# A change to a kernel

A Trainium2 kernel in raw Bass. Each change is traced through the code before it is run; then its result is given, and at the end why.

## The inputs

From the reference program:

~~~python
kernel_name = 'mk_xattn_seq_d1_seqx_r4_1e631f'
~~~

The reference program's inputs, by name, type and shape:

~~~text
x: float32 [32, 256, 256]
ctx_768: float32 [32, 256, 192]
L0_xattn_ln1_g: float32 [256]
L0_xattn_ln1_b: float32 [256]
L0_xattn_ln2_g: float32 [256]
L0_xattn_ln2_b: float32 [256]
L0_xattn_ln3_g: float32 [256]
L0_xattn_ln3_b: float32 [256]
L0_xattn_sa_wq: float32 [256, 1024]
L0_xattn_sa_wk: float32 [256, 1024]
L0_xattn_sa_wv: float32 [256, 1024]
L0_xattn_sa_wo: float32 [1024, 256]
L0_xattn_sa_bo: float32 [256]
L0_xattn_ca_wq: float32 [256, 1024]
L0_xattn_ca_wk: float32 [192, 1024]
L0_xattn_ca_wv: float32 [192, 1024]
L0_xattn_ca_wo: float32 [1024, 256]
L0_xattn_ca_bo: float32 [256]
L0_xattn_ff_w1: float32 [256, 2048]
L0_xattn_ff_b1: float32 [2048]
L0_xattn_ff_w2: float32 [1024, 256]
L0_xattn_ff_b2: float32 [256]
~~~

## The kernel

This version passes the check below. Parts that the changes do not touch are left out, as marked.

~~~python
from contextlib import ExitStack
import concourse.bass as bass
from concourse import mybir
F32 = mybir.dt.float32
F32R = mybir.dt.float32r
ALU = mybir.AluOpType
ACT = mybir.ActivationFunctionType
AX_X = mybir.AxisListType.X
P = 128
D = 256
DK = D // P
S = 256
IT = S // P
H = 16
DH = 64
DA = H * DH
PAIRS = H // 2
HALF = PAIRS // 2
EPS = 1e-5
SCALE = DH ** -0.5
DFF = 4 * D
FT = DFF // P
# ... lines 23 to 51 stand in the diff
    if m >= lag:
        return (t, m - lag) if "cur" in parts else None
    return (t - 1, m - lag + PAIRS) if "prv" in parts else None
def batch_of(t, part):
    return t - 1 if part == "prv" else t if part == "cur" else t + 1
def at_least(eng, sem, value):
    if not (isinstance(value, int) and value <= 0):
        eng.wait_ge(sem, value)
def over_batches(eng, batches, iteration, unroll=1):
    iteration(-1, FILL, 1)
    iteration(0, START, 0)
    with eng.Fori(1, batches - unroll, unroll) as t:
        for i in range(unroll):
            iteration(t + i if i else t, STEADY, (1 + i) % 2)
    iteration(batches - 1, LAST, 1)
    iteration(batches, DRAIN, 0)
def block_kernel(nc, x, ctx, ln1_g, ln1_b, ln2_g, ln2_b, ln3_g, ln3_b, sa_wq, sa_wk, sa_wv, sa_wo, sa_bo,
                 ca_wq, ca_wk, ca_wv, ca_wo, ca_bo, ff_w1, ff_b1, ff_w2, ff_b2, out):
    B = x.shape[0]
    DC = ctx.shape[2]
    stack = ExitStack()
    with stack:
        def sb(name, shape, dt=F32):
            return stack.enter_context(nc.sbuf_tensor(name, shape, dt))
        def psum(name, shape):
            return stack.enter_context(nc.psum_tensor(name, shape, F32))
        def sem(name):
            return stack.enter_context(nc.semaphore(name))
        x_sa = nc.dram_tensor("x_sa_dram", (B, S, D), F32).ap()
# ... lines 81 to 88 stand in the diff
        ln_gb = sb("ln_gb", [P, 3, 2, DK])
        b1_col = sb("b1_col", [P, 2 * FT])
        out_bias = sb("out_bias", [P, 3, D])
        ident = sb("ident", [P, P])
        neg_half = sb("neg_half", [P, IT])
        eps = sb("eps", [P, IT])
        x_ln = sb("x_ln", [P, IT, D])
        x_n = sb("x_n", [P, IT, D])
        ctx_in = sb("ctx_in", [P, IT, DK * P])
        x_res = sb("x_res", [P, IT, D])
        x_rb = sb("x_rb", [P, IT, D])
        x_out = sb("x_out", [P, IT, D])
        bn = sb("bn", [P, IT, 6])
        mean_var = sb("mean_var", [P, IT, 2])
        var_eps = sb("var_eps", [P, IT])
        rstd = sb("rstd", [P, IT])
        hT_full = sb("hT_full", [P, 2, DK, S])
        hT_hi = sb("hT_hi", [P, 2, DK, S], F32R)
        hT_lo = sb("hT_lo", [P, 2, DK, S], F32R)
        qk_hi = sb("qk_hi", [P, PAIRS, 2, S], F32R)
        qk_lo = sb("qk_lo", [P, PAIRS, 2, S], F32R)
        v_hl = sb("v_hl", [P, IT, H, 2 * DH], F32R)
        probs = sb("probs", [P, 2, 2 * IT, S])
        neg_max = sb("neg_max", [P, 2, 2 * IT])
        row_sum = sb("row_sum", [P, 2, 2 * IT])
        row_inv = sb("row_inv", [P, 2, 2 * IT])
        pT_hi = sb("pT_hi", [P, 2, 2, 2 * S], F32R)
        pT_lo = sb("pT_lo", [P, 2, 2, 2 * S], F32R)
        o_lo = sb("o_lo", [DH, 2 * S])
        o_sum = sb("o_sum", [P, 2, S])
        a_hi = sb("a_hi", [P, PAIRS, S], F32R)
        a_lo = sb("a_lo", [P, PAIRS, S], F32R)
        gate = sb("gate", [P, 2, S])
        hid = sb("hid", [P, 2, S])
        const_ready = sem("const_ready")
        ident_zero = sem("ident_zero")
        param_ld = sem("param_ld")
        stage_ld = [sem("stage_ld0"), sem("stage_ld1")]
        w_hi_done = sem("w_hi_done")
        w_done = sem("w_done")
        class NormSemaphores:
            def __init__(self, name):
# ... lines 131 to 139 left out
                self.x_hi = sem(f"{name}_x_hi")
                self.x_lo = sem(f"{name}_x_lo")
                self.xrb_done = sem(f"{name}_xrb_done")
        class AttentionPass(NormSemaphores):
            def __init__(self, name, norm, x_in, x_to, ctx_rows, weights, w0, before):
                super().__init__(name)
                self.norm, self.x_in, self.x_to, self.weights, self.w0, self.before = norm, x_in, x_to, weights, w0, before
# ... lines 147 to 157 stand in the diff
                self.max_done = sem(f"{name}_max_done")
                self.exp_done = sem(f"{name}_exp_done")
                self.inv_done = sem(f"{name}_inv_done")
                self.norm_done = sem(f"{name}_norm_done")
                self.pt_full = sem(f"{name}_pt_full")
                self.pt_hi = sem(f"{name}_pt_hi")
                self.pt_lo = sem(f"{name}_pt_lo")
                self.o_full = sem(f"{name}_o_full")
                self.o_bot = sem(f"{name}_o_bot")
# ... lines 167 to 173 stand in the diff
                self.x_mid = sem(f"{name}_x_mid")
                self.p_full = sem(f"{name}_p_full")
                self.gate_done = sem(f"{name}_gate_done")
                self.hid_done = sem(f"{name}_hid_done")
                self.u_hi = sem(f"{name}_u_hi")
# ... lines 179 to 182 left out
        ca = AttentionPass("ca", 1, x_sa, x_ca, [P, DC - P], [(ca_wq, SCALE), (ca_wk, 1.0), (ca_wv, 1.0), (ca_wo, 1.0)], 4, sa)
        ff = FeedForwardPass("ff")
        passes = (sa, ca)
        w1_v = ff_w1.rearrange("(k p) n -> p k n", p=P)
        staged = [(w, scale, slot) for ph in passes for slot, (w, scale) in enumerate(ph.weights)]
        staged += [(w1_v[:, 0, :], 1.0, 0), (w1_v[:, 1, :], 1.0, 1), (ff_w2, 1.0, 2)]
        def w_pieces(n):
            w = staged[n][0]
            if w.shape[0] == P:
                return [(w, P, slice(0, WCOLS))]
            if w.shape[0] % P:
                cols = w.shape[1]
                return [(w[0:P, :], P, slice(0, cols)), (w[P:, :], w.shape[0] - P, slice(cols, 2 * cols))]
            return [(w.rearrange("(k p) n -> p k n", p=P), P, slice(0, WCOLS))]
        def tiles(a):
            return a.rearrange("(i p) d -> p i d", p=P)
        def f32(a):
            return a.bitcast(F32)
        block = stack.enter_context(nc.Block())
        @block.sync
        def _(sp):
            def load_weight(n):
                if n >= 2:
                    sp.wait_ge(w_done, n - 1)
                for w, rows, cols in w_pieces(n):
                    dst = w_stage[0:rows, n % 2, cols]
                    if len(w.shape) == 3:
                        dst = dst.rearrange("p (k n) -> p k n", k=w.shape[1])
                    sp.dma_start(dst, w).then_inc(stage_ld[n % 2], 16)
            def attention(ph):
                def iteration(t, parts, _parity):
                    if "nxt" in parts:
                        at_least(sp, ph.ln_done, t + 1)
                        sp.dma_start(x_ln[:], tiles(ph.x_in[t + 1])).then_inc(ph.x_ld, 16)
                        if ph.kv:
                            at_least(sp, ph.x_full, ph.x_units * (t + 1))
                            sp.dma_start(ctx_in[:, :, 0:DC], tiles(ctx[t + 1])).then_inc(ph.ctx_ld, 16)
                    if parts == FILL:
                        for n in range(4):
                            load_weight(ph.w0 + n)
                    if "cur" in parts:
# ... lines 224 to 230 stand in the diff
            for i, (g, b) in enumerate(((ln1_g, ln1_b), (ln2_g, ln2_b), (ln3_g, ln3_b))):
                sp.dma_start(ln_gb[:, i, 0, :], g.rearrange("(k p) -> p k", p=P),
                             allow_slow_non_contiguous=True).then_inc(param_ld, 16)
                sp.dma_start(ln_gb[:, i, 1, :], b.rearrange("(k p) -> p k", p=P),
                             allow_slow_non_contiguous=True).then_inc(param_ld, 16)
            sp.dma_start(b1_col[:], ff_b1.rearrange("(k p) -> p k", p=P),
                             allow_slow_non_contiguous=True).then_inc(param_ld, 16)
            for i, b in enumerate((sa_bo, ca_bo, ff_b2)):
                sp.dma_start(out_bias[:, i, :], b.unsqueeze(0).broadcast_to([P, D])).then_inc(param_ld, 16)
            for ph in passes:
                attention(ph)
            def iteration(t, parts, _parity):
                if "nxt" in parts:
                    at_least(sp, ff.ln_done, t + 1)
                    sp.dma_start(x_ln[:], tiles(x_ca[t + 1])).then_inc(ff.x_ld, 16)
                if parts == FILL:
                    for n in range(8, 11):
                        load_weight(n)
                if "cur" in parts:
                    at_least(sp, ff.xrb_done, t)
                    sp.dma_start(x_res[:], tiles(x_ca[t])).then_inc(ff.res_ld, 16)
                if "prv" in parts:
                    sp.wait_ge(ff.y_done, 2 * t)
                    sp.dma_start(tiles(out[t - 1]), x_out[:]).then_inc(ff.stored, 16)
            over_batches(sp, B, iteration, unroll=2)
            sp.wait_ge(ff.stored, 16 * B)
        @block.tensor
        def _(pe):
            def product(dst, pairs, start=True, stop=True):
                terms = [(a, b) for a_hi_, a_lo_, b_hi_, b_lo_ in pairs
                         for a, b in ((a_hi_, b_hi_), (a_hi_, b_lo_), (a_lo_, b_hi_))]
                for n, (a, b) in enumerate(terms):
                    last = nc.tensor.matmul(dst, a, b, start=start and n == 0, stop=stop and n == len(terms) - 1)
                return last
# ... lines 265 to 271 stand in the diff
                        for n, (q, k) in enumerate(((qk_hi, qk_hi), (qk_hi, qk_lo), (qk_lo, qk_hi))):
                            for hd, part in enumerate((LEFT, RIGHT)):
                                last = nc.tensor.matmul(s_ps[:, m % 2, hd, it * S:(it + 1) * S], q[part, m, 0, rows],
                                                        k[part, m, 1, :], start=n == 0, stop=n == 2)
                    last.then_inc(ph.s_full, 1)
                def transpose_probs(t, m):
                    g = t * PAIRS + m
                    pe.wait_ge(ph.norm_done, g + 1)
                    at_least(pe, ph.pt_lo, g)
                    for hd in range(2):
                        for jt in range(IT):
                            for it in range(IT):
# ... lines 284 to 308 stand in the diff
                        m = unit[1]
# ... lines 310 to 325 stand in the diff
                        k = unit[1]
                        if k == 0:
                            pe.wait_ge(ph.ln_done, b + 1)
                        elif k == DK:
# ... lines 330 to 357 stand in the diff
                attention(ph)
            def hidden(t, m, parity):
                g = t * FT + m
                if m == 0:
                    pe.wait_ge(ff.x_lo, DK * (t + 1))
                at_least(pe, ff.hid_done, g - 3)
                for half in range(2):
                    cols = slice(half * DFF + m * P, half * DFF + (m + 1) * P)
                    last = product(s_ps[:, m % 4 // 2, m % 2, half * S:(half + 1) * S],
                                   [(w_hi[:, k, cols], w_lo[:, k, cols], hT_hi[:, parity, k, :], hT_lo[:, parity, k, :])
                                    for k in range(DK)])
                last.then_inc(ff.p_full, 1)
            def down(b, m):
# ... lines 371 to 377 stand in the diff
                                   start=m == 0, stop=m == FT - 1)
                    if m == FT - 1:
                        last.then_inc(ff.w2_full, 1)
            def iteration(t, parts, parity):
                if parts == START:
                    pe.wait_ge(w_done, len(staged))
                for m in range(FT):
                    if "cur" in parts:
# ... lines 386 to 388 left out
                    if m >= 2 and "cur" in parts:
                        down(t, m - 2)
                    if m == FT - 2 and "nxt" in parts:
                        pe.wait_ge(ff.ln_done, t + 2)
                        for k in range(DK):
                            at_least(pe, ff.x_mid, DK * (t + 1) + k - 1)
                            for it in range(IT):
                                last = nc.tensor.transpose(pt_ps[:, k, it * P:(it + 1) * P],
                                                           x_n[:, it, k * P:(k + 1) * P], ident[:])
                            last.then_inc(ff.x_full, 1)
            over_batches(pe, B, iteration, unroll=2)
        @block.scalar
        def _(act):
            def split_weight(n):
# ... lines 403 to 407 left out
                for i, (_, rows, cols) in enumerate(pieces):
                    op = nc.scalar.activation(w_hi[0:rows, slot, cols], w_stage[0:rows, n % 2, cols], ACT.Copy, scale=scale)
                op.then_inc(w_hi_done, 1)
            def attention(ph):
                def split_probs(t, m):
# ... lines 413 to 420 stand in the diff
                    for r in range(2 * IT):
                        op = nc.scalar.activation(probs[:, m % 2, r, :], s_ps[:, m % 2, r // IT, r % IT * S:(r % IT + 1) * S],
# ... lines 423 to 474 stand in the diff
                attention(ph)
            def gelu(t, m):
                g = t * FT + m
                act.wait_ge(ff.p_full, g + 1)
                at_least(act, ff.hid_done, g - 1)
                nc.scalar.activation(gate[:, m % 2, :], s_ps[:, m % 4 // 2, m % 2, S:2 * S], ACT.Gelu,
                                     bias=b1_col[:, FT + m:FT + m + 1]).then_inc(ff.gate_done, 1)
            def hidden_hi(t, m):
                act.wait_ge(ff.hid_done, t * FT + m + 1)
# ... lines 484 to 490 stand in the diff
                    if "cur" in parts:
                        gelu(t, m)
                        if m:
                            hidden_hi(t, m - 1)
                        if m == FT - 1:
                            hidden_hi(t, m)
                    if m == FT - 2 and "nxt" in parts:
                        for k in range(DK):
                            act.wait_ge(ff.x_full, DK * (t + 1) + k + 1)
                            nc.scalar.activation(hT_hi[:, 1 - parity, k, :], pt_ps[:, k, 0:S], ACT.Identity,
                                                 scale=ln_gb[:, 2, 0, k:k + 1],
                                                 bias=ln_gb[:, 2, 1, k:k + 1]).then_inc(ff.x_hi, 1)
            over_batches(act, B, iteration, unroll=2)
        @block.vector
        def _(dve):
            def split_weight(n):
                dve.wait_ge(w_hi_done, n + 1)
                _, scale, slot = staged[n]
                for _, rows, cols in w_pieces(n):
                    op = nc.vector.scalar_tensor_tensor(w_lo[0:rows, slot, cols], w_stage[0:rows, n % 2, cols], scale,
                                                        f32(w_hi[0:rows, slot, cols]), ALU.mult, ALU.subtract)
                op.then_inc(w_done, 1)
            def norm_statistics(ph, b):
                dve.wait_ge(ph.x_ld, 16 * (b + 1))
                for it in range(IT):
                    op = nc.vector.bn_stats(bn[:, it, :], x_ln[:, it, :])
                op.then_inc(ph.bn_done, 1)
            def norm_moments(ph):
                for it in range(IT):
                    op = nc.vector.bn_aggr(mean_var[:, it, :], bn[:, it, :])
                op.then_inc(ph.stats_done, 1)
            def normalise(ph, b):
                dve.wait_ge(ph.rstd_ready, b + 1)
                for it in range(IT):
                    op = nc.vector.tensor_scalar(x_n[:, it, :], x_ln[:, it, :], mean_var[:, it, 0:1], rstd[:, it:it + 1],
                                                 ALU.subtract, ALU.mult)
                op.then_inc(ph.ln_done, 1)
            def attention(ph):
                def maxima(t, m):
                    dve.wait_ge(ph.s_full, t * PAIRS + m + 1)
                    nc.vector.tensor_reduce(neg_max[:, m % 2, :], s_ps[:, m % 2, :, :].rearrange("p h (i j) -> p (h i) j", j=S),
                                            AX_X, ALU.max, negate=True).then_inc(ph.max_done, 1)
                def invert_sums(t, m):
                    dve.wait_ge(ph.exp_done, t * PAIRS + m + 1)
                    nc.vector.reciprocal(row_inv[:, m % 2, :], row_sum[:, m % 2, :]).then_inc(ph.inv_done, 1)
                def split_probs(t, m):
# ... lines 537 to 599 stand in the diff
                            normalise(ph, t + 1)
# ... lines 601 to 609 stand in the diff
                attention(ph)
            def gated(t, m):
                g = t * FT + m
                dve.wait_ge(ff.gate_done, g + 1)
                at_least(dve, ff.u_lo, g - 1)
                nc.vector.scalar_tensor_tensor(hid[:, m % 2, :], s_ps[:, m % 4 // 2, m % 2, 0:S], b1_col[:, m:m + 1],
                                               gate[:, m % 2, :], ALU.add, ALU.mult).then_inc(ff.hid_done, 1)
            def iteration(t, parts, parity):
                for m in range(FT):
                    if m == 3 and "nxt" in parts:
                        dve.wait_ge(ff.bn_done, t + 2)
                    if "cur" in parts:
                        gated(t, m)
                    if m == 3 and "nxt" in parts:
                        norm_moments(ff)
# ... lines 625 to 631 stand in the diff
                        norm_statistics(ff, t + 1)
                    if m == 4 and "nxt" in parts:
                        normalise(ff, t + 1)
                        if parts == FILL:
                            for n in range(8, 11):
                                split_weight(n)
                    if m == FT - 2 and "nxt" in parts:
                        for k in range(DK):
                            dve.wait_ge(ff.x_hi, DK * (t + 1) + k + 1)
                            nc.vector.tensor_scalar(hT_full[:, 1 - parity, k, :], pt_ps[:, k, 0:S], ln_gb[:, 2, 0, k:k + 1],
                                                    ln_gb[:, 2, 1, k:k + 1], ALU.mult, ALU.add).then_inc(ff.x_mid, 1)
            over_batches(dve, B, iteration, unroll=2)
        @block.gpsimd
        def _(pool):
# ... lines 646 to 648 left out
            nc.gpsimd.memset(ident[:], 0.0).then_inc(ident_zero, 1)
            pool.wait_ge(ident_zero, 1)
            nc.gpsimd.affine_select(out=ident[:], in_=ident[:], compare_op=ALU.not_equal, fill=1.0, base=0,
# ... lines 652 to 654 left out
            def deviation(ph, b):
                pool.wait_ge(ph.stats_done, b + 1)
                nc.gpsimd.tensor_tensor(var_eps[:], mean_var[:, :, 1], eps[:], ALU.add).then_inc(ph.eps_done, 1)
                pool.wait_ge(ph.eps_done, b + 1)
                nc.gpsimd.tensor_tensor(rstd[:], var_eps[:], neg_half[:], ALU.pow).then_inc(ph.rstd_ready, 1)
            def residual(ph, b, bias):
                pool.wait_ge(ph.res_ld, 16 * (b + 1))
                nc.gpsimd.tensor_tensor(x_rb[:], x_res[:], out_bias[:, bias:bias + 1, :].broadcast_to([P, IT, D]),
                                        ALU.add).then_inc(ph.xrb_done, 1)
            def attention(ph):
                def split_heads(t, m, part):
                    g = batch_of(t, part) * PAIRS + m
                    pool.wait_ge(ph.a_hi_done, g + 1)
                    nc.gpsimd.tensor_tensor(a_lo[:, m, :], o_sum[:, m % 2, :], f32(a_hi[:, m, :]), ALU.subtract).then_inc(ph.a_done, 1)
                def normalise(t, m):
                    pool.wait_ge(ph.inv_done, t * PAIRS + m + 1)
                    nc.gpsimd.tensor_tensor(probs[:, m % 2, :, :], probs[:, m % 2, :, :],
# ... lines 672 to 685 stand in the diff
                            if part in parts:
                                split_heads(t, pair, part)
                        if m == 2 and "nxt" in parts:
# ... lines 689 to 698 stand in the diff
                attention(ph)
            def hidden_lo(t, m):
                pool.wait_ge(ff.u_hi, t * FT + m + 1)
                nc.gpsimd.tensor_tensor(a_lo[:, m, :], hid[:, m % 2, :], f32(a_hi[:, m, :]), ALU.subtract).then_inc(ff.u_lo, 1)
            def iteration(t, parts, parity):
                for m in range(FT):
                    if "cur" in parts:
                        hidden_lo(t, m)
                    if m == 2 and "cur" in parts:
                        at_least(pool, ff.y_done, IT * t)
                        residual(ff, t, 2)
                    if m == 3 and "nxt" in parts:
                        deviation(ff, t + 1)
                    if m == FT - 2 and "nxt" in parts:
                        for k in range(DK):
                            pool.wait_ge(ff.x_mid, DK * (t + 1) + k + 1)
                            nc.gpsimd.tensor_tensor(hT_lo[:, 1 - parity, k, :], hT_full[:, 1 - parity, k, :],
                                                    f32(hT_hi[:, 1 - parity, k, :]), ALU.subtract).then_inc(ff.x_lo, 1)
            over_batches(pool, B, iteration, unroll=2)
# ... lines 718 to 736 left out
~~~

## The check

Each version is built for the chip and then run in the instruction-level simulator with its race detector on. The run must end, and the outputs must be finite and agree with the reference within bounds. A version can fail by a data race, a semaphore race, a deadlock, NaN or inf, wrong values, a read of memory that it has not written, or a refusal by the build. The simulator fills memory that was never written with NaN and refuses most reads of bytes that still belong to an earlier tile.

## Change 1, to the kernel above

~~~diff
--- before.py
+++ after.py
@@ -23,29 +23,38 @@
 WCOLS = 2048
 FILL, START, STEADY, LAST, DRAIN = ("nxt",), ("cur", "nxt"), ("prv", "cur", "nxt"), ("prv", "cur"), ("prv",)
 LEFT, RIGHT = slice(0, DH), slice(DH, 2 * DH)
-class Slots:
+class Units:
     def __init__(self, x_units, batches):
-        order = []
-        for m in range(PAIRS):
-            order += [(u, part) for u, part in f1_units(m, x_units)]
-        self.order, self.batches = order, batches
+        self.order = [unit for m in range(PAIRS) for unit in units_of(m, x_units)]
+        self.batches = batches
         self.before_loop = self._size(FILL) + self._size(START)
-        self.total = self.before_loop + (batches - 2) * len(order) + self._size(LAST) + self._size(DRAIN)
+        self.total = self.before_loop + (batches - 2) * len(self.order) + self._size(LAST) + self._size(DRAIN)
+        assert len(self.order) % 2 == 0
     def _size(self, parts):
         return sum(part in parts for _, part in self.order)
+    def _ahead(self, t, parts):
+        if parts in (FILL, START):
+            return self._size(FILL) if parts == START else 0
+        if parts == DRAIN:
+            return self.total - self._size(DRAIN)
+        return self.before_loop
+    def _place(self, unit, parts):
+        return [u for u, part in self.order if part in parts].index(unit)
     def through(self, t, unit, parts):
-        place = 1 + [u for u, part in self.order if part in parts].index(unit)
-        if isinstance(t, int) and t < 1:
-            return place + (self._size(FILL) if t == 0 else 0)
-        if isinstance(t, int) and t == self.batches:
-            return self.total - self._size(DRAIN) + place
-        return (t - 1) * len(self.order) + self.before_loop + place
-def f1_units(m, x_units):
+        n = self._ahead(t, parts) + self._place(unit, parts) + 1
+        return (t - 1) * len(self.order) + n if parts in (STEADY, LAST) else n
+    def ahead(self, t, parts):
+        n = self._ahead(t, parts)
+        return (t - 1) * len(self.order) + n if parts in (STEADY, LAST) else n
+    def bank(self, unit, parts):
+        return (self._ahead(None, parts) + self._place(unit, parts)) % 2
+def units_of(m, x_units):
     early = [(("wo", 0, 0), "prv"), (("wo", 0, 1), "prv"), (("o", 7), "prv"), (("v", 1, 1), "cur"),
              (("wo", 1, 0), "prv"), (("wo", 1, 1), "prv"), (("o", 3), "cur"), (("v", 0, 1), "nxt")][m]
+    qk = (("qk", m + HALF), "cur") if m < HALF else (("qk", m - HALF), "nxt")
     late = [(("o", 5), "prv"), (("o", 6), "prv"), (("v", 1, 0), "cur"), (("o", 0), "cur"),
             (("o", 1), "cur"), (("o", 2), "cur"), (("v", 0, 0), "nxt"), (("o", 4), "cur")][m]
-    return [early, late] + ([(("x", k), "nxt") for k in range(x_units)] if m == 3 else [])
+    return [early, qk, late] + ([(("x", k), "nxt") for k in range(x_units)] if m == 3 else [])
 def heads_split(m):
     return [[(4, "prv")], [(5, "prv")], [(6, "prv"), (7, "prv")], [], [(0, "cur")], [(1, "cur")], [(2, "cur"), (3, "cur")], []][m]
 def pair_behind(t, m, lag, parts):
@@ -81,8 +90,7 @@
         x_ca = nc.dram_tensor("x_ca_dram", (B, S, D), F32).ap()
         s_ps = psum("s_ps", [P, 2, 2, IT * S])
         pt_ps = psum("pt_ps", [P, 2, 2 * S])
-        f0_ps = psum("f0_ps", [P, 2 * S])
-        f1_ps = psum("f1_ps", [P, 2 * S])
+        unit_ps = psum("unit_ps", [P, 2, 2 * S])
         w_hi = sb("w_hi", [P, 4, WCOLS], F32R)
         w_lo = sb("w_lo", [P, 4, WCOLS], F32R)
         w_stage = sb("w_stage", [P, 2, WCOLS])
@@ -147,11 +155,10 @@
                 self.kv = 1 if ctx_rows else 0
                 self.kv_rows = ctx_rows or [P] * DK
                 self.x_units = DK * (2 if ctx_rows else 1)
-                self.slots = Slots(self.x_units, B)
+                self.units = Units(self.x_units, B)
                 self.ctx_ld = sem(f"{name}_ctx_ld")
                 self.qk_full = sem(f"{name}_qk_full")
                 self.qk_hi = sem(f"{name}_qk_hi")
-                self.qk_lo = sem(f"{name}_qk_lo")
                 self.v_full = sem(f"{name}_v_full")
                 self.v_hi = sem(f"{name}_v_hi")
                 self.s_full = sem(f"{name}_s_full")
@@ -167,7 +174,7 @@
                 self.a_hi_done = sem(f"{name}_a_hi_done")
                 self.a_done = sem(f"{name}_a_done")
                 self.wo_full = sem(f"{name}_wo_full")
-                self.f1_done = sem(f"{name}_f1_done")
+                self.unit_done = sem(f"{name}_unit_done")
         class FeedForwardPass(NormSemaphores):
             def __init__(self, name):
                 super().__init__(name)
@@ -224,7 +231,7 @@
                         at_least(sp, ph.xrb_done, t)
                         sp.dma_start(x_res[:], tiles(ph.x_in[t])).then_inc(ph.res_ld, 16)
                     if "prv" in parts:
-                        sp.wait_ge(ph.f1_done, ph.slots.through(t, ("wo", 1, 1), parts))
+                        sp.wait_ge(ph.unit_done, ph.units.through(t, ("wo", 1, 1), parts))
                         sp.dma_start(tiles(ph.x_to[t - 1]), x_out[:]).then_inc(ph.stored, 16)
                 over_batches(sp, B, iteration)
                 sp.wait_ge(ph.stored, 16 * B)
@@ -265,7 +272,6 @@
             def attention(ph):
                 def scores(t, m):
                     g = t * PAIRS + m
-                    pe.wait_ge(ph.qk_lo, g + 1)
                     at_least(pe, ph.exp_done, g - 1)
                     for it in range(IT):
                         rows = slice(it * P, (it + 1) * P)
@@ -284,25 +290,26 @@
                                 last = nc.tensor.transpose(pt_ps[:, hd, jt * S + it * P:jt * S + (it + 1) * P],
                                                            probs[:, m % 2, hd * IT + it, jt * P:(jt + 1) * P], ident[:])
                     last.then_inc(ph.pt_full, 1)
-                def project_qk(b, m):
-                    if isinstance(b, int) and b == 0 and m == 0:
-                        pe.wait_ge(w_done, ph.w0 + 2)
-                    pe.wait_ge(ph.x_lo, ph.x_units * (b + 1))
-                    at_least(pe, ph.qk_lo, b * PAIRS + m)
-                    cols = [slice(k * DA + m * P, k * DA + (m + 1) * P) for k in range(DK)]
-                    product(f0_ps[:, 0:S], [(w_hi[:, 0, cols[k]], w_lo[:, 0, cols[k]], hT_hi[:, 0, k, :], hT_lo[:, 0, k, :])
-                                            for k in range(DK)])
-                    product(f0_ps[:, S:2 * S],
-                            [(w_hi[0:r, 1, cols[k]], w_lo[0:r, 1, cols[k]], hT_hi[0:r, ph.kv, k, :], hT_lo[0:r, ph.kv, k, :])
-                             for k, r in enumerate(ph.kv_rows)]).then_inc(ph.qk_full, 1)
-                def f1_unit(t, parts, unit, part):
+                def run_unit(t, parts, unit, part):
                     b = batch_of(t, part)
-                    at_least(pe, ph.f1_done, ph.slots.through(t, unit, parts) - 1)
-                    if unit[0] == "wo":
+                    bank = unit_ps[:, ph.units.bank(unit, parts), :]
+                    at_least(pe, ph.unit_done, ph.units.through(t, unit, parts) - 2)
+                    if unit[0] == "qk":
+                        m = unit[1]
+                        if parts == FILL and m == 0:
+                            pe.wait_ge(w_done, ph.w0 + 2)
+                        pe.wait_ge(ph.x_lo, ph.x_units * (b + 1))
+                        cols = [slice(k * DA + m * P, k * DA + (m + 1) * P) for k in range(DK)]
+                        product(bank[:, 0:S], [(w_hi[:, 0, cols[k]], w_lo[:, 0, cols[k]], hT_hi[:, 0, k, :], hT_lo[:, 0, k, :])
+                                               for k in range(DK)])
+                        product(bank[:, S:2 * S],
+                                [(w_hi[0:r, 1, cols[k]], w_lo[0:r, 1, cols[k]], hT_hi[0:r, ph.kv, k, :], hT_lo[0:r, ph.kv, k, :])
+                                 for k, r in enumerate(ph.kv_rows)]).then_inc(ph.qk_full, 1)
+                    elif unit[0] == "wo":
                         _, half, it = unit
                         pe.wait_ge(ph.a_done, b * PAIRS + (half + 1) * HALF)
                         rows = slice(it * P, (it + 1) * P)
-                        product(f1_ps[:, 0:D],
+                        product(bank[:, 0:D],
                                 [(a_hi[:, m, rows], a_lo[:, m, rows], w_hi[:, 3, m * D:(m + 1) * D], w_lo[:, 3, m * D:(m + 1) * D])
                                  for m in range(half * HALF, (half + 1) * HALF)]).then_inc(ph.wo_full, 1)
                     elif unit[0] == "o":
@@ -310,16 +317,16 @@
                         pe.wait_ge(ph.pt_lo, b * PAIRS + m + 1)
                         for hd in range(2):
                             for n, (jt, pT) in enumerate((jt, pT) for jt in range(IT) for pT in (pT_hi, pT_lo)):
-                                last = nc.tensor.matmul(f1_ps[:, hd * S:(hd + 1) * S], v_hl[:, jt, 2 * m + hd, :],
+                                last = nc.tensor.matmul(bank[:, hd * S:(hd + 1) * S], v_hl[:, jt, 2 * m + hd, :],
                                                         pT[:, m % 2, hd, jt * S:(jt + 1) * S], start=n == 0, stop=n == 3)
                         last.then_inc(ph.o_full, 1)
                     elif unit[0] == "v":
                         _, c, jt = unit
-                        if isinstance(b, int) and b == 0 and c == 0 and jt == 0:
+                        if parts == FILL and jt == 0:
                             pe.wait_ge(w_done, ph.w0 + 3)
                         rows = slice(jt * P, (jt + 1) * P)
                         cols = [slice(k * DA + c * 2 * S, k * DA + (c + 1) * 2 * S) for k in range(DK)]
-                        product(f1_ps[:],
+                        product(bank,
                                 [(hT_hi[0:r, ph.kv, k, rows], hT_lo[0:r, ph.kv, k, rows], w_hi[0:r, 2, cols[k]], w_lo[0:r, 2, cols[k]])
                                  for k, r in enumerate(ph.kv_rows)]).then_inc(ph.v_full, 1)
                     else:
@@ -330,28 +337,24 @@
                             pe.wait_ge(ph.ctx_ld, 16 * (b + 1))
                         src, k = (x_n, k) if k < DK else (ctx_in, k - DK)
                         for it in range(IT):
-                            last = nc.tensor.transpose(f1_ps[:, it * P:(it + 1) * P], src[:, it, k * P:(k + 1) * P], ident[:])
+                            last = nc.tensor.transpose(bank[:, it * P:(it + 1) * P], src[:, it, k * P:(k + 1) * P], ident[:])
                         last.then_inc(ph.x_full, 1)
                 def iteration(t, parts, _parity):
                     if parts == START:
                         pe.wait_ge(w_done, ph.w0 + 4)
                     for m in range(PAIRS):
-                        early, late, *xs = f1_units(m, ph.x_units)
+                        early, qk, *late = units_of(m, ph.x_units)
+                        if early[1] in parts:
+                            run_unit(t, parts, *early)
                         if "cur" in parts:
                             scores(t, m)
+                        if qk[1] in parts:
+                            run_unit(t, parts, *qk)
                         if behind := pair_behind(t, m, 2, parts):
                             transpose_probs(*behind)
-                        if early[1] in parts:
-                            f1_unit(t, parts, *early)
-                        if m < HALF and "cur" in parts:
-                            project_qk(t, m + HALF)
-                        if m >= HALF and "nxt" in parts:
-                            project_qk(t + 1, m - HALF)
-                        if late[1] in parts:
-                            f1_unit(t, parts, *late)
-                        for unit in xs:
+                        for unit in late:
                             if unit[1] in parts:
-                                f1_unit(t, parts, *unit)
+                                run_unit(t, parts, *unit)
                 over_batches(pe, B, iteration)
             pe.wait_ge(const_ready, 4)
             for ph in passes:
@@ -371,7 +374,7 @@
                 pe.wait_ge(ff.u_lo, b * FT + m + 1)
                 if m == 0:
                     at_least(pe, ff.y_done, IT * b)
-                for it, bank in enumerate((f0_ps, f1_ps)):
+                for it, bank in enumerate((unit_ps[:, 0, :], unit_ps[:, 1, :])):
                     rows = slice(it * P, (it + 1) * P)
                     last = product(bank[:, 0:D], [(a_hi[:, m, rows], a_lo[:, m, rows],
                                                    w_hi[:, 2, m * D:(m + 1) * D], w_lo[:, 2, m * D:(m + 1) * D])],
@@ -413,8 +416,8 @@
                     act.wait_ge(ph.pt_full, t * PAIRS + m + 1)
                     nc.scalar.copy(pT_hi[:, m % 2, :, :], pt_ps[:]).then_inc(ph.pt_hi, 1)
                 def split_heads(t, m, parts):
-                    done = ph.slots.through(t, ("wo", 0, 0), parts) - 1 if m == HALF else ph.slots.through(t, ("o", m), parts)
-                    act.wait_ge(ph.f1_done, done)
+                    done = ph.units.ahead(t, parts) if m == HALF else ph.units.through(t, ("o", m), parts)
+                    act.wait_ge(ph.unit_done, done)
                     nc.scalar.copy(a_hi[:, m, :], o_sum[:, m % 2, :]).then_inc(ph.a_hi_done, 1)
                 def exponentials(t, m):
                     act.wait_ge(ph.max_done, t * PAIRS + m + 1)
@@ -423,52 +426,52 @@
                                                   ACT.Exp, bias=neg_max[:, m % 2, r:r + 1],
                                                   accum_out=row_sum[:, m % 2, r:r + 1])
                     op.then_inc(ph.exp_done, 1)
-                def f1_unit(t, unit, part):
+                def split_unit(t, parts, unit, part):
                     b = batch_of(t, part)
-                    if unit[0] == "o":
+                    bank = unit_ps[:, ph.units.bank(unit, parts), :]
+                    if unit[0] == "qk":
+                        act.wait_ge(ph.qk_full, b * PAIRS + unit[1] + 1)
+                        nc.scalar.copy(qk_hi[:, unit[1], :, :], bank.rearrange("p (a s) -> p a s", a=2)).then_inc(ph.qk_hi, 1)
+                    elif unit[0] == "o":
                         act.wait_ge(ph.o_full, b * PAIRS + unit[1] + 1)
-                        nc.scalar.copy(o_lo[:], f1_ps[DH:P, :]).then_inc(ph.o_bot, 1)
+                        nc.scalar.copy(o_lo[:], bank[DH:P, :]).then_inc(ph.o_bot, 1)
                     elif unit[0] == "v":
                         _, c, jt = unit
                         act.wait_ge(ph.v_full, 4 * b + 2 * c + jt + 1)
                         nc.scalar.copy(v_hl[:, jt, c * PAIRS:(c + 1) * PAIRS, LEFT],
-                                       f1_ps[:].rearrange("p (h d) -> p h d", d=DH)).then_inc(ph.v_hi, 1)
+                                       bank.rearrange("p (h d) -> p h d", d=DH)).then_inc(ph.v_hi, 1)
                     elif unit[0] == "x":
                         k = unit[1]
                         act.wait_ge(ph.x_full, ph.x_units * b + k + 1)
                         if k < DK:
-                            nc.scalar.activation(hT_hi[:, 0, k, :], f1_ps[:, 0:S], ACT.Identity,
+                            nc.scalar.activation(hT_hi[:, 0, k, :], bank[:, 0:S], ACT.Identity,
                                                  scale=ln_gb[:, ph.norm, 0, k:k + 1],
                                                  bias=ln_gb[:, ph.norm, 1, k:k + 1]).then_inc(ph.x_hi, 1)
                         else:
                             rows = ph.kv_rows[k - DK]
-                            nc.scalar.copy(hT_hi[0:rows, 1, k - DK, :], f1_ps[0:rows, 0:S]).then_inc(ph.x_hi, 1)
+                            nc.scalar.copy(hT_hi[0:rows, 1, k - DK, :], bank[0:rows, 0:S]).then_inc(ph.x_hi, 1)
                 def iteration(t, parts, _parity):
                     if parts == FILL:
                         if ph.before:
-                            act.wait_ge(ph.before.f1_done, ph.before.slots.total)
+                            act.wait_ge(ph.before.unit_done, ph.before.units.total)
                         for n in range(4):
                             split_weight(ph.w0 + n)
                     for m in range(PAIRS):
-                        early, late, *xs = f1_units(m, ph.x_units)
+                        early, qk, *late = units_of(m, ph.x_units)
                         if behind := pair_behind(t, m, 1, parts):
                             exponentials(*behind)
-                        if behind := pair_behind(t, m, 2, parts):
-                            split_probs(*behind)
                         if early[1] in parts:
-                            f1_unit(t, *early)
+                            split_unit(t, parts, *early)
                         for pair, part in heads_split(m):
                             if part in parts:
                                 split_heads(t, pair, parts)
-                        tile = (t, m + HALF) if m < HALF else (t + 1, m - HALF)
-                        if ("cur" if m < HALF else "nxt") in parts:
-                            act.wait_ge(ph.qk_full, tile[0] * PAIRS + tile[1] + 1)
-                            nc.scalar.copy(qk_hi[:, tile[1], :, :], f0_ps[:].rearrange("p (a s) -> p a s", a=2)).then_inc(ph.qk_hi, 1)
-                        if late[1] in parts:
-                            f1_unit(t, *late)
-                        for unit in xs:
+                        if qk[1] in parts:
+                            split_unit(t, parts, *qk)
+                        if behind := pair_behind(t, m, 2, parts):
+                            split_probs(*behind)
+                        for unit in late:
                             if unit[1] in parts:
-                                f1_unit(t, *unit)
+                                split_unit(t, parts, *unit)
                 over_batches(act, B, iteration)
             act.wait_ge(param_ld, 16 * 10)
             for ph in passes:
@@ -484,7 +487,7 @@
                 nc.scalar.copy(a_hi[:, m, :], hid[:, m % 2, :]).then_inc(ff.u_hi, 1)
             def iteration(t, parts, parity):
                 if parts == FILL:
-                    act.wait_ge(ca.f1_done, ca.slots.total)
+                    act.wait_ge(ca.unit_done, ca.units.total)
                     for n in range(8, 11):
                         split_weight(n)
                 for m in range(FT):
@@ -537,63 +540,64 @@
                     dve.wait_ge(ph.pt_hi, t * PAIRS + m + 1)
                     nc.vector.tensor_tensor(pT_lo[:, m % 2, :, :], pt_ps[:], f32(pT_hi[:, m % 2, :, :]),
                                             ALU.subtract).then_inc(ph.pt_lo, 1)
-                def f1_unit(t, parts, unit, part):
+                def finish_unit(t, parts, unit, part):
                     b = batch_of(t, part)
-                    if unit[0] == "o":
+                    bank = unit_ps[:, ph.units.bank(unit, parts), :]
+                    if unit[0] == "qk":
+                        m = unit[1]
+                        dve.wait_ge(ph.qk_hi, b * PAIRS + m + 1)
+                        op = nc.vector.tensor_tensor(qk_lo[:, m, :, :], bank.rearrange("p (a s) -> p a s", a=2),
+                                                     f32(qk_hi[:, m, :, :]), ALU.subtract)
+                    elif unit[0] == "o":
                         g = b * PAIRS + unit[1]
                         dve.wait_ge(ph.o_bot, g + 1)
                         at_least(dve, ph.a_done, g - 1)
                         for hd, part in enumerate((LEFT, RIGHT)):
                             cols = slice(hd * S, (hd + 1) * S)
-                            op = nc.vector.tensor_tensor(o_sum[part, unit[1] % 2, :], f1_ps[LEFT, cols], o_lo[:, cols], ALU.add)
+                            op = nc.vector.tensor_tensor(o_sum[part, unit[1] % 2, :], bank[LEFT, cols], o_lo[:, cols], ALU.add)
                     elif unit[0] == "v":
                         _, c, jt = unit
                         dve.wait_ge(ph.v_hi, 4 * b + 2 * c + jt + 1)
                         heads = slice(c * PAIRS, (c + 1) * PAIRS)
-                        op = nc.vector.tensor_tensor(v_hl[:, jt, heads, RIGHT], f1_ps[:].rearrange("p (h d) -> p h d", d=DH),
+                        op = nc.vector.tensor_tensor(v_hl[:, jt, heads, RIGHT], bank.rearrange("p (h d) -> p h d", d=DH),
                                                      f32(v_hl[:, jt, heads, LEFT]), ALU.subtract)
                     elif unit[0] == "x":
                         k = unit[1]
                         dve.wait_ge(ph.x_hi, ph.x_units * b + k + 1)
                         if k < DK:
-                            op = nc.vector.tensor_scalar(hT_full[:, 0, k, :], f1_ps[:, 0:S], ln_gb[:, ph.norm, 0, k:k + 1],
+                            op = nc.vector.tensor_scalar(hT_full[:, 0, k, :], bank[:, 0:S], ln_gb[:, ph.norm, 0, k:k + 1],
                                                          ln_gb[:, ph.norm, 1, k:k + 1], ALU.mult, ALU.add)
                         else:
                             rows = ph.kv_rows[k - DK]
-                            op = nc.vector.tensor_copy(hT_full[0:rows, 1, k - DK, :], f1_ps[0:rows, 0:S])
+                            op = nc.vector.tensor_copy(hT_full[0:rows, 1, k - DK, :], bank[0:rows, 0:S])
                     else:
                         _, half, it = unit
                         dve.wait_ge(ph.wo_full, 4 * b + 2 * half + it + 1)
                         if half == 0:
                             dve.wait_ge(ph.xrb_done, b + 1)
                             at_least(dve, ph.stored, 16 * b)
-                            op = nc.vector.tensor_tensor(x_out[:, it, :], f1_ps[:, 0:D], x_rb[:, it, :], ALU.add)
+                            op = nc.vector.tensor_tensor(x_out[:, it, :], bank[:, 0:D], x_rb[:, it, :], ALU.add)
                         else:
-                            dve.wait_ge(ph.f1_done, ph.slots.through(t, ("wo", 0, it), parts))
-                            op = nc.vector.tensor_tensor(x_out[:, it, :], f1_ps[:, 0:D], x_out[:, it, :], ALU.add)
-                    op.then_inc(ph.f1_done, 1)
+                            dve.wait_ge(ph.unit_done, ph.units.through(t, ("wo", 0, it), parts))
+                            op = nc.vector.tensor_tensor(x_out[:, it, :], bank[:, 0:D], x_out[:, it, :], ALU.add)
+                    op.then_inc(ph.unit_done, 1)
                 def iteration(t, parts, _parity):
                     for m in range(PAIRS):
-                        early, late, *xs = f1_units(m, ph.x_units)
+                        early, qk, *late = units_of(m, ph.x_units)
+                        if early[1] in parts:
+                            finish_unit(t, parts, *early)
+                        if behind := pair_behind(t, m, 1, parts):
+                            invert_sums(*behind)
                         if m == 2 and "nxt" in parts:
                             dve.wait_ge(ph.bn_done, t + 2)
                         if "cur" in parts:
                             maxima(t, m)
                         if m == 2 and "nxt" in parts:
                             norm_moments(ph)
-                        if behind := pair_behind(t, m, 1, parts):
-                            invert_sums(*behind)
+                        if qk[1] in parts:
+                            finish_unit(t, parts, *qk)
                         if behind := pair_behind(t, m, 2, parts):
                             split_probs(*behind)
-                        if early[1] in parts:
-                            f1_unit(t, parts, *early)
-                        tile = (t, m + HALF) if m < HALF else (t + 1, m - HALF)
-                        if ("cur" if m < HALF else "nxt") in parts:
-                            dve.wait_ge(ph.qk_hi, tile[0] * PAIRS + tile[1] + 1)
-                            nc.vector.tensor_tensor(qk_lo[:, tile[1], :, :], f0_ps[:].rearrange("p (a s) -> p a s", a=2),
-                                                    f32(qk_hi[:, tile[1], :, :]), ALU.subtract).then_inc(ph.qk_lo, 1)
-                        if late[1] in parts:
-                            f1_unit(t, parts, *late)
                         if m == 1 and "nxt" in parts:
                             norm_statistics(ph, t + 1)
                         if m == 3 and "nxt" in parts:
@@ -601,9 +605,9 @@
                             if parts == FILL:
                                 for n in range(4):
                                     split_weight(ph.w0 + n)
-                        for unit in xs:
+                        for unit in late:
                             if unit[1] in parts:
-                                f1_unit(t, parts, *unit)
+                                finish_unit(t, parts, *unit)
                 over_batches(dve, B, iteration)
             dve.wait_ge(param_ld, 16 * 10)
             for ph in passes:
@@ -625,7 +629,7 @@
                     if m == 1 and "prv" in parts:
                         dve.wait_ge(ff.xrb_done, t)
                         at_least(dve, ff.stored, 16 * (t - 1))
-                        for it, bank in enumerate((f0_ps, f1_ps)):
+                        for it, bank in enumerate((unit_ps[:, 0, :], unit_ps[:, 1, :])):
                             dve.wait_ge(ff.w2_full, IT * (t - 1) + it + 1)
                             nc.vector.tensor_tensor(x_out[:, it, :], bank[:, 0:D], x_rb[:, it, :], ALU.add).then_inc(ff.y_done, 1)
                     if m == 2 and "nxt" in parts:
@@ -672,14 +676,13 @@
                                             row_inv[:, m % 2, :].unsqueeze(2).broadcast_to([P, 2 * IT, S]),
                                             ALU.mult).then_inc(ph.norm_done, 1)
                 def input_lo(t, parts, unit):
-                    pool.wait_ge(ph.f1_done, ph.slots.through(t, unit, parts))
+                    pool.wait_ge(ph.unit_done, ph.units.through(t, unit, parts))
                     k = unit[1]
                     side, k, rows = (0, k, P) if k < DK else (1, k - DK, ph.kv_rows[k - DK])
                     nc.gpsimd.tensor_tensor(hT_lo[0:rows, side, k, :], hT_full[0:rows, side, k, :],
                                             f32(hT_hi[0:rows, side, k, :]), ALU.subtract).then_inc(ph.x_lo, 1)
                 def iteration(t, parts, _parity):
                     for m in range(PAIRS):
-                        early, late, *xs = f1_units(m, ph.x_units)
                         if behind := pair_behind(t, m, 1, parts):
                             normalise(*behind)
                         for pair, part in heads_split(m):
@@ -689,10 +692,10 @@
                             deviation(ph, t + 1)
                         if m == 5 and "cur" in parts:
                             if "prv" in parts:
-                                pool.wait_ge(ph.f1_done, ph.slots.through(t, ("wo", 0, 1), parts))
+                                pool.wait_ge(ph.unit_done, ph.units.through(t, ("wo", 0, 1), parts))
                             residual(ph, t, ph.norm)
-                        for unit, part in xs:
-                            if part in parts:
+                        for unit, part in units_of(m, ph.x_units):
+                            if unit[0] == "x" and part in parts:
                                 input_lo(t, parts, unit)
                 over_batches(pool, B, iteration)
             for ph in passes:
~~~

### Trace

1. Hunks in order.
 - `Slots` becomes `Units`: one order with `early, qk, late` and x units per slot; `ahead` and `bank` added.
 - `f0_ps` and `f1_ps` merge into `unit_ps [P, 2, 2*S]`.
 - `qk_lo` semaphore removed; `f1_done` becomes `unit_done`.
 - SP: the store wait is renamed.
 - PE: `scores` loses its `qk_lo` wait; `run_unit` waits for `through - 2`; early moves before scores, transposes go after qk.
 - `down` uses the two unit banks.
 - ACT: `split_unit` takes over qk; split_probs moves after qk; `split_heads` uses `ahead` for pair 4.
 - DVE: `finish_unit` takes over qk; early and `invert_sums` move before `maxima`.
 - FF: bank names, and ACT's FILL wait becomes `ca.unit_done` through `ca.units.total`. Pool: waits renamed, x units filtered from `units_of`.

2. PSUM space. `s_ps` is 2*2*512 fp32, 4 banks; `pt_ps` is 2; `unit_ps` is 2*512 fp32, 2. The total is 8, as before, and each half of `unit_ps` fills one bank.

3. Numbering. The order holds 24 + 2 = 26 units for sa and 28 for ca, so the assert holds and `(t-1)*len` does not change parity; `bank` with `t=None` agrees with `through`. For sa FILL is x0, x1, qk0, qk1, qk2, v00, v01, qk3 (8 units). START begins at 9. DRAIN is wo00, o5, wo01, o6, o7, wo10, wo11 and ends at `total`. PE, ACT and DVE all visit early, qk, late, xs, so the counts line up.

4. Do scores still follow qk without `qk_lo`? In FILL the last PE wait is for qk3, `unit_done >= 6`, which covers qk0 to qk2. START scores(0,0) needs qk0: covered. qk4 waits for 7 and qk5 for 8, so scores(0,3) finds qk3 finished. scores(0,4) needs unit 9, and x1 (unit 17) has waited for 15. Steady trips have four slots between. The removed wait is replaced by `ph.units.through(t, unit, parts) - 2`.

5. Bank reuse. Unit n waits for unit n-2 by DVE, and DVE's finish of qk, o, v and x waits for ACT's read of the same bank (`qk_hi`, `o_bot`, `v_hi`, `x_hi`). PE on n and DVE on n-1 use different banks. Between passes, ca x0 waits for `ln_done >= 1`, which needs `x_ld`, behind `sp.wait_ge(ph.stored, 16 * B)`, and so behind wo11. No collision.

6. The moved order on ACT and PE: can `exponentials(p)` overwrite `probs[p % 2]` before transposes(p-2)? ACT's slot p has `split_probs(p-2)`, waiting for `pt_full`, before slot p+1's exponentials. `neg_max` is covered by DVE's invert(p-2) in slot p-1; `row_inv` by split_probs(p-2) in slot p through `norm_done`. `pt_ps` keeps `at_least(pe, ph.pt_lo, g)`.

7. pT buffers. Pair 6 is split in slot 0 and read by o6 in slot 1 late; pair 0 of the next batch is transposed in slot 2, after o6 on PE. The Trainium skill's tensor engine page says MATMULs complete in program order, so `pt_full` also implies that o6 has read. The other pairs have the same spacing.

8. The lag went from one unit to two, so every single buffer between ACT and DVE needs a look. `qk_hi`, `v_hl` and `hT_hi` are indexed by unit. `o_lo` is `sb("o_lo", [DH, 2 * S])`, one copy for all pairs. ACT writes it: `nc.scalar.copy(o_lo[:], bank[DH:P, :]).then_inc(ph.o_bot, 1)`, after `o_full` alone. DVE reads it: `bank[LEFT, cols], o_lo[:, cols], ALU.add`. Does something hold ACT's next write until DVE has read? PE's unit wait could, but it now guarantees units two back.

9. Are two o units ever adjacent? Slot 1 is wo01, qk5, o6; slot 2 starts with o7. Slot 5 is wo11, qk1, o2; slot 6 starts with o3. Both pairs are neighbours. In sa START, with no prv, the list from unit 9 is: qk4 9, qk5 10, qk6 11, v10 12, v11 13, qk7 14, o0 15, x0 16, x1 17, qk0 18, o1 19, qk1 20, o2 21, o3 22.
 PE's o3 waits for `unit_done >= 22 - 2 = 20`, which is qk1, not o2 at 21.

10. Other orderings for o2 to o3.
 - PE o3 also waits for `pt_lo` of pair 3. DVE does that split in slot 5 before its late unit o2, so it proves nothing of o2's read.
 - ACT after copying o2 runs `exponentials` for pair 5 at slot 6, waiting for `max_done` of pair 5. DVE's `maxima` of slot 5 also precedes o2. Then comes early o3.
 - ACT's `split_heads` for pair 2, which waits through o2, is listed at m = 6 but issued after `early`, so after the o3 copy.
 - DVE o2 waits for `o_bot` and `a_done`; those order it after its own inputs and after Pool's read of `o_sum`, not before o3's copy.
 So ACT's write of `o_lo` for o3 and DVE's two reads for o2 are ordered by nothing. Under the former `through - 1`, o3 would have waited for o2 itself.

11. Same for o6 to o7: PE o7 waits up to qk5 (or wo01 in DRAIN) and for `pt_lo` of pair 7, which DVE finishes in slot 1 before o6. In a steady trip ACT's exponentials of pair 1 wait only for slot 1's maxima. It is the same gap.

12. Deadlock. DVE early needs ACT early, which follows exponentials(m-1) and thus maxima of slot m-1. o7's `a_done` needs Pool's pair 5 in slot 1; o3's needs pair 1 in slot 5. In a steady trip the unit wait of PE's late, x units apart, reaches only slot m's early. `ahead` for pair 4 counts o4, the last unit of the earlier trip. No cycle.

13. `a_hi`: pair 0 is rewritten in slot 4 after o0 is done, later than wo01. `v_hl` c=0 is rewritten after o3 in slot 6, c=1 after o7 in slot 2; PE order holds both. `o_sum` is held by `at_least(dve, ph.a_done, g - 1)`.

14. Weighing: banks, counts and the dropped `qk_lo` close. The single `o_lo` buffer does not: a write-after-read between ACT and DVE, first reachable in sa's START trip at o2/o3. The missing order is there on every schedule, whether or not the bytes come out wrong. The forecast is a data race on `o_lo`.

Verdict before the run: it fails with a data race (chance of passing: 4 in 100).

### Result

The version failed with a data race.

~~~text
RaceCondition: Single-core race (core 0)
WRITE(o_lo) without proper synchronization with prior op READ(o_lo) which is DVE instruction #54, but this WRITE is only synchronized with DVE instructions through #53.
Prior Instruction I-5247 : DVE TensorTensor wait:S[sa_a_done]>=1 out=[dt.float32@o_sum_set:[[512, 64], [1, 256]]] in=[dt.float32@unit_ps_set:[[1024, 64], [1, 256]], dt.float32@o_lo_set:[[512, 64], [1, 256]]] op=AluOpType.add 
Current Instruction I-4102 : ACT TensorCopy wait:S[sa_o_full]>=4 out=[dt.float32@o_lo_set:[[512, 64], [1, 512]]] in=[dt.float32@unit_ps_set+66048:[[1024, 64], [1, 512]]]  update:S[sa_o_bot]++1
~~~

## Trying a fix

Step 10 found this fault: ACT I-4102, whose `S[sa_o_full]>=4` marks o3, writes the single `o_lo` without waiting for DVE #54, o2's read; its order reaches only #53. A copy per pair parity, indexed on both engines, keeps the two-unit lag and covers step 11's o6/o7.

~~~diff
--- before.py
+++ after.py
@@ -123,5 +123,5 @@
         pT_hi = sb("pT_hi", [P, 2, 2, 2 * S], F32R)
         pT_lo = sb("pT_lo", [P, 2, 2, 2 * S], F32R)
-        o_lo = sb("o_lo", [DH, 2 * S])
+        o_lo = sb("o_lo", [DH, 2, 2 * S])
         o_sum = sb("o_sum", [P, 2, S])
         a_hi = sb("a_hi", [P, PAIRS, S], F32R)
@@ -435,5 +435,5 @@
                     elif unit[0] == "o":
                         act.wait_ge(ph.o_full, b * PAIRS + unit[1] + 1)
-                        nc.scalar.copy(o_lo[:], bank[DH:P, :]).then_inc(ph.o_bot, 1)
+                        nc.scalar.copy(o_lo[:, unit[1] % 2, :], bank[DH:P, :]).then_inc(ph.o_bot, 1)
                     elif unit[0] == "v":
                         _, c, jt = unit
@@ -555,5 +555,6 @@
                         for hd, part in enumerate((LEFT, RIGHT)):
                             cols = slice(hd * S, (hd + 1) * S)
-                            op = nc.vector.tensor_tensor(o_sum[part, unit[1] % 2, :], bank[LEFT, cols], o_lo[:, cols], ALU.add)
+                            op = nc.vector.tensor_tensor(o_sum[part, unit[1] % 2, :], bank[LEFT, cols],
+                                                         o_lo[:, unit[1] % 2, cols], ALU.add)
                     elif unit[0] == "v":
                         _, c, jt = unit
~~~

A half of `o_lo` returns two pairs later, at least two units on, so PE's `through - 2` wait and `o_full` order ACT's write behind DVE's read. Pair parity continues across batches, and `before.units.total` separates the passes. The extra 2 KiB per partition brings the printed SBUF tensors to about 206 KiB, under 208. The remaining buffers recount cleanly; tight space or a hidden race is the leftover risk. Chance of passing: 88 in 100.

The patched version passed the check.

The pass confirms that the two halves of `o_lo` hold in the simulator; the patched version was not run on a chip. It cures the fault: o3 now writes o1's half, which PE's wait already covers, and no wait was added. The merged banks, the `through - 2` lag and the dropped `qk_lo` wait all stay. It gives up 2 KiB per partition. The same three lines mend o6 and o7, which the message did not name.

## Why change 1 failed

A buffer that one engine fills and another reads needs as many copies as its users can be in flight, or a wait that orders the next write behind the last read. The rule follows from the semaphores in the code. Before the change, `f1_unit` waited for `through(t, unit, parts) - 1`, so the next unit's matmuls, and the ACT copy behind them, followed DVE's adds.

A chip could be harmed: the Trainium skill's architecture page says that engines run in parallel, synchronise only by semaphores, and that unsynced access to the same memory is a real hazard. No run on a chip is shown.

The trace in hindsight. Steps 8, 9 and 10 decided it and hold: one `o_lo`, o2 and o3 adjacent, and a PE wait that reaches 20 while o2 is 21. The message names that pair.

Step 11's second place follows from the code, though the message does not name it. The pass of the patched version, which still has no `qk_lo` wait and keeps the merged banks, supports steps 4, 5 and 12 for the simulator. The call that builds `sa` is in left-out lines, so step 3's 26 units and step 9's numbers take it to have no context rows; o2 and o3 are neighbours in the order either way.

To carry over. When a wait that kept one unit in flight is loosened to allow two, list every single-copy buffer passed between the consuming engines, not only the PSUM banks, and check each pair of adjacent units that use it against the new wait value.
